# Earlier start of the gate/up projection: new PSUM bank table and re-interleaved tensor, vector and scalar engine schedules

A Trainium2 kernel in raw Bass, reviewed for correctness before it was run.

## The reference

~~~python
import numpy as np
import jax
import jax.numpy as jnp
def _softmax(x, axis=-1):
    return jax.nn.softmax(x, axis=axis)
def _gelu(x):
    return jax.nn.gelu(x, approximate=True)
def _silu(x):
    return jax.nn.silu(x)
def _sigmoid(x):
    return jax.nn.sigmoid(x)
def _layernorm(x, axis=-1, eps=1e-05):
    m = jnp.mean(x, axis=axis, keepdims=True)
    v = jnp.var(x, axis=axis, keepdims=True)
    return (x - m) / jnp.sqrt(v + eps)
def _scatter_add(tgt, idx, src, axis=0):
    return tgt.at[idx].add(src)
def _segment_sum(src, seg, n):
    return jax.ops.segment_sum(src, seg, n)
kernel_name = 'mk_xattn_ffn_d2_seqx_r8_f9e1e2'
def setup_inputs(seed: int=0):
    np.random.seed(seed)
    _w = jnp.asarray
    def _rec_inputs():
        import jax
        import jax.numpy as jnp
        _rk = jax.random.key(seed)
        x = -0.000125 + 0.9999 * jax.random.normal(jax.random.fold_in(_rk, 1), (8, 128, 256), jnp.float32)
        _lenS = 128 - jax.random.randint(jax.random.fold_in(_rk, 7), (8,), 0, max(1, 128 // 4) + 1, jnp.int32)
        _lenS2 = 128 - jax.random.randint(jax.random.fold_in(_rk, 8), (8,), 0, max(1, 128 // 4) + 1, jnp.int32)
        _ctx_2048P = jax.random.normal(jax.random.fold_in(_rk, 11), (8, 16, 256), jnp.float32)
        _ctx_2048c = jax.random.dirichlet(jax.random.fold_in(_rk, 511), 0.3 * jnp.ones((16,), jnp.float32), (8, 128))
        _ctx_2048t = jnp.einsum('bsk,bkd->bsd', _ctx_2048c, _ctx_2048P)
        _ctx_2048t = _ctx_2048t * jax.lax.rsqrt(jnp.mean(jnp.square(_ctx_2048t)) + 1e-12) * 0.953939
        ctx_2048 = -1.52775e-05 + 0.999936 * (_ctx_2048t + 0.3 * jax.random.normal(jax.random.fold_in(_rk, 611), (8, 128, 256), jnp.float32))
        return (x, ctx_2048)
    x, ctx_2048 = _rec_inputs()
    def _L0_xattn_setup():
        import jax, jax.numpy as jnp
        import numpy as np
        B, DIM1, DIM2, LATENT, T = (16, 128, 128, 64, 256)
        LN_EPS = 1e-05
        key = jax.random.key(seed)
        ks = jax.random.split(key, 8)
        def xavier(k, shape):
            fan_out, fan_in = shape
            std = float(np.sqrt(2.0 / (fan_in + fan_out)))
            return jax.random.normal(k, shape, dtype=jnp.float32) * std
        return {'input1': jax.random.normal(ks[0], (B, DIM1, T), dtype=jnp.float32), 'input2': jax.random.normal(ks[1], (B, DIM2, T), dtype=jnp.float32), 'theta_w': xavier(ks[2], (LATENT, DIM2)), 'theta_b': jnp.zeros((LATENT,), jnp.float32), 'phi_w': xavier(ks[3], (LATENT, DIM1)), 'phi_b': jnp.zeros((LATENT,), jnp.float32), 'g_w': xavier(ks[4], (LATENT, DIM1)), 'g_b': jnp.zeros((LATENT,), jnp.float32), 'ln_gamma': jnp.ones((LATENT, T), jnp.float32), 'ln_beta': jnp.zeros((LATENT, T), jnp.float32), 'out_w': xavier(ks[5], (DIM2, LATENT)), 'out_b': jnp.zeros((DIM2,), jnp.float32)}
    _L0_xattn_all = _L0_xattn_setup()
    _L0_xattn_in = {k: v for k, v in _L0_xattn_all.items() if k in ('theta_w', 'theta_b', 'phi_w', 'phi_b', 'g_w', 'g_b', 'ln_gamma', 'ln_beta', 'out_w', 'out_b')}
    del _L0_xattn_all
    def _L0_ffn_setup():
        import jax, jax.numpy as jnp
        import numpy as np
        ACT_BITS = 8
        EPS = 1e-05
        def act_quant(x, bits=ACT_BITS):
            qb = float(2 ** (bits - 1))
            scale = qb / jnp.clip(jnp.max(jnp.abs(x), axis=-1, keepdims=True), EPS)
            xq = jnp.clip(jnp.round(x * scale), -qb, qb - 1) / scale
            return x + jax.lax.stop_gradient(xq - x)
        def weight_quant(w):
            scale = 1.0 / jnp.clip(jnp.mean(jnp.abs(w)), EPS)
            wq = jnp.clip(jnp.round(w * scale), -1.0, 1.0) / scale
            return w + jax.lax.stop_gradient(wq - w)
        def fwht(x):
            shape = x.shape
            n = shape[-1]
            x = x.reshape(-1, n)
            h = 1
            while h < n:
                x = x.reshape(-1, n // (2 * h), 2, h)
                a, b = (x[..., 0, :], x[..., 1, :])
                x = jnp.stack([a + b, a - b], axis=-2).reshape(-1, n)
                h *= 2
            return (x * (1.0 / np.sqrt(n)).astype(np.float32)).reshape(shape)
        def bitlinear(x, w):
            return jnp.einsum('bsh,oh->bso', act_quant(x), weight_quant(w))
        def h_bitlinear(x, w):
            return jnp.einsum('bsh,oh->bso', act_quant(fwht(x)), weight_quant(w))
        key = jax.random.key(seed)
        k1, k2, k3, k4 = jax.random.split(key, 4)
        H, I = (256, 1024)
        B, S = (4, 256)
        std_in = 1.0 / np.sqrt(H)
        std_mid = 1.0 / np.sqrt(I)
        return {'x': jax.random.normal(k1, (B, S, H), dtype=jnp.float32), 'w_gate': jax.random.normal(k2, (I, H), dtype=jnp.float32) * std_in, 'w_up': jax.random.normal(k3, (I, H), dtype=jnp.float32) * std_in, 'w_down': jax.random.normal(k4, (H, I), dtype=jnp.float32) * std_mid}
    _L0_ffn_all = _L0_ffn_setup()
    _L0_ffn_in = {k: v for k, v in _L0_ffn_all.items() if k in ('w_gate', 'w_up', 'w_down')}
    del _L0_ffn_all
    def _L1_xattn_setup():
        import jax, jax.numpy as jnp
        import numpy as np
        D_MODEL = 256
        NUM_HEADS = 16
        HEAD_DIM = D_MODEL // NUM_HEADS
        def _fq_sym(x, axis):
            s = jnp.max(jnp.abs(x), axis=axis, keepdims=True) / 127.0
            s = jnp.maximum(s, 1e-08)
            q = jnp.clip(jnp.round(x / s), -127.0, 127.0) * s
            return x + jax.lax.stop_gradient(q - x)
        def _fq_unsigned(x, axis):
            s = jnp.max(x, axis=axis, keepdims=True) / 255.0
            s = jnp.maximum(s, 1e-08)
            q = jnp.clip(jnp.round(x / s), 0.0, 255.0) * s
            return x + jax.lax.stop_gradient(q - x)
        key = jax.random.key(seed)
        ks = jax.random.split(key, 8)
        B, N, M, C = (2, 256, 64, D_MODEL)
        return {'x': jax.random.normal(ks[0], (B, N, C), jnp.float32), 'cond': jax.random.normal(ks[1], (B, M, C), jnp.float32), 'Wq': jax.random.normal(ks[2], (C, C), jnp.float32) * 0.02, 'bq': jnp.zeros((C,), jnp.float32), 'Wkv': jax.random.normal(ks[3], (C, 2 * C), jnp.float32) * 0.02, 'bkv': jnp.zeros((2 * C,), jnp.float32), 'Wp': jax.random.normal(ks[4], (C, C), jnp.float32) * 0.02, 'bp': jnp.zeros((C,), jnp.float32)}
    _L1_xattn_all = _L1_xattn_setup()
    _L1_xattn_in = {k: v for k, v in _L1_xattn_all.items() if k in ('Wq', 'bq', 'Wkv', 'bkv', 'Wp', 'bp')}
    del _L1_xattn_all
    def _L1_ffn_setup():
        import jax, jax.numpy as jnp
        import numpy as np
        B, S, D, F = (4, 256, 256, 1024)
        EPS = 1e-05
        def activation_quant(x):
            scale = 127.0 / jnp.clip(jnp.max(jnp.abs(x), axis=-1, keepdims=True), EPS, None)
            return jnp.clip(jnp.round(x * scale), -128.0, 127.0) / scale
        def weight_quant(w):
            scale = 1.0 / jnp.clip(jnp.mean(jnp.abs(w)), EPS, None)
            return jnp.clip(jnp.round(w * scale), -1.0, 1.0) / scale
        def bitlinear(x, w, b):
            xq = activation_quant(x)
            wq = weight_quant(w)
            return jnp.einsum('bsd,fd->bsf', xq, wq) + b
        def layernorm(x, gamma, beta):
            mu = jnp.mean(x, axis=-1, keepdims=True)
            var = jnp.var(x, axis=-1, keepdims=True)
            return (x - mu) * jax.lax.rsqrt(var + EPS) * gamma + beta
        key = jax.random.key(seed)
        ks = jax.random.split(key, 7)
        return {'x': jax.random.normal(ks[0], (B, S, D), dtype=jnp.float32), 'w1': jax.random.normal(ks[1], (F, D), dtype=jnp.float32) * D ** (-0.5), 'b1': jax.random.normal(ks[2], (F,), dtype=jnp.float32) * 0.01, 'gamma': jnp.ones((F,), dtype=jnp.float32), 'beta': jnp.zeros((F,), dtype=jnp.float32), 'w2': jax.random.normal(ks[3], (D, F), dtype=jnp.float32) * F ** (-0.5), 'b2': jax.random.normal(ks[4], (D,), dtype=jnp.float32) * 0.01}
    _L1_ffn_all = _L1_ffn_setup()
    _L1_ffn_in = {k: v for k, v in _L1_ffn_all.items() if k in ('w1', 'b1', 'gamma', 'beta', 'w2', 'b2')}
    del _L1_ffn_all
    return {'x': x, 'ctx_2048': ctx_2048, 'L0_xattn_theta_w': _L0_xattn_in['theta_w'], 'L0_xattn_theta_b': _L0_xattn_in['theta_b'], 'L0_xattn_phi_w': _L0_xattn_in['phi_w'], 'L0_xattn_phi_b': _L0_xattn_in['phi_b'], 'L0_xattn_g_w': _L0_xattn_in['g_w'], 'L0_xattn_g_b': _L0_xattn_in['g_b'], 'L0_xattn_ln_gamma': _L0_xattn_in['ln_gamma'], 'L0_xattn_ln_beta': _L0_xattn_in['ln_beta'], 'L0_xattn_out_w': _L0_xattn_in['out_w'], 'L0_xattn_out_b': _L0_xattn_in['out_b'], 'L0_ffn_w_gate': _L0_ffn_in['w_gate'], 'L0_ffn_w_up': _L0_ffn_in['w_up'], 'L0_ffn_w_down': _L0_ffn_in['w_down'], 'L1_xattn_Wq': _L1_xattn_in['Wq'], 'L1_xattn_bq': _L1_xattn_in['bq'], 'L1_xattn_Wkv': _L1_xattn_in['Wkv'], 'L1_xattn_bkv': _L1_xattn_in['bkv'], 'L1_xattn_Wp': _L1_xattn_in['Wp'], 'L1_xattn_bp': _L1_xattn_in['bp'], 'L1_ffn_w1': _L1_ffn_in['w1'], 'L1_ffn_b1': _L1_ffn_in['b1'], 'L1_ffn_gamma': _L1_ffn_in['gamma'], 'L1_ffn_beta': _L1_ffn_in['beta'], 'L1_ffn_w2': _L1_ffn_in['w2'], 'L1_ffn_b2': _L1_ffn_in['b2']}
def reference(x, ctx_2048, L0_xattn_theta_w, L0_xattn_theta_b, L0_xattn_phi_w, L0_xattn_phi_b, L0_xattn_g_w, L0_xattn_g_b, L0_xattn_ln_gamma, L0_xattn_ln_beta, L0_xattn_out_w, L0_xattn_out_b, L0_ffn_w_gate, L0_ffn_w_up, L0_ffn_w_down, L1_xattn_Wq, L1_xattn_bq, L1_xattn_Wkv, L1_xattn_bkv, L1_xattn_Wp, L1_xattn_bp, L1_ffn_w1, L1_ffn_b1, L1_ffn_gamma, L1_ffn_beta, L1_ffn_w2, L1_ffn_b2):
    import jax
    import jax.numpy as jnp
    def _L0_xattn_ref(input1, input2, theta_w, theta_b, phi_w, phi_b, g_w, g_b, ln_gamma, ln_beta, out_w, out_b):
        import jax, jax.numpy as jnp
        import numpy as np
        B, DIM1, DIM2, LATENT, T = (16, 128, 128, 64, 256)
        LN_EPS = 1e-05
        theta_x = jnp.einsum('ld,bdt->btl', theta_w, input2) + theta_b
        phi_x = jnp.einsum('ld,bdt->blt', phi_w, input1) + phi_b[:, None]
        scores = jnp.einsum('btl,bls->bts', theta_x, phi_x)
        p = jax.nn.softmax(scores, axis=-1)
        g_x = jnp.einsum('ld,bdt->btl', g_w, input1) + g_b
        t_x = jnp.einsum('bts,bsl->blt', p, g_x)
        mu = jnp.mean(t_x, axis=(1, 2), keepdims=True)
        var = jnp.var(t_x, axis=(1, 2), keepdims=True)
        h = (t_x - mu) * jax.lax.rsqrt(var + LN_EPS) * ln_gamma + ln_beta
        h = jax.nn.relu(h)
        w_t = jnp.einsum('ol,blt->bot', out_w, h) + out_b[None, :, None]
        return w_t + input2
    def _L0_ffn_ref(x, w_gate, w_up, w_down):
        import jax, jax.numpy as jnp
        import numpy as np
        ACT_BITS = 8
        EPS = 1e-05
        def act_quant(x, bits=ACT_BITS):
            qb = float(2 ** (bits - 1))
            scale = qb / jnp.clip(jnp.max(jnp.abs(x), axis=-1, keepdims=True), EPS)
            xq = jnp.clip(jnp.round(x * scale), -qb, qb - 1) / scale
            return x + jax.lax.stop_gradient(xq - x)
        def weight_quant(w):
            scale = 1.0 / jnp.clip(jnp.mean(jnp.abs(w)), EPS)
            wq = jnp.clip(jnp.round(w * scale), -1.0, 1.0) / scale
            return w + jax.lax.stop_gradient(wq - w)
        def fwht(x):
            shape = x.shape
            n = shape[-1]
            x = x.reshape(-1, n)
            h = 1
            while h < n:
                x = x.reshape(-1, n // (2 * h), 2, h)
                a, b = (x[..., 0, :], x[..., 1, :])
                x = jnp.stack([a + b, a - b], axis=-2).reshape(-1, n)
                h *= 2
            return (x * (1.0 / np.sqrt(n)).astype(np.float32)).reshape(shape)
        def bitlinear(x, w):
            return jnp.einsum('bsh,oh->bso', act_quant(x), weight_quant(w))
        def h_bitlinear(x, w):
            return jnp.einsum('bsh,oh->bso', act_quant(fwht(x)), weight_quant(w))
        gate = bitlinear(x, w_gate)
        up = bitlinear(x, w_up)
        intermediate = jax.nn.silu(gate) * up
        return h_bitlinear(intermediate, w_down)
    def _L1_xattn_ref(x, cond, Wq, bq, Wkv, bkv, Wp, bp):
        import jax, jax.numpy as jnp
        import numpy as np
        D_MODEL = 256
        NUM_HEADS = 16
        HEAD_DIM = D_MODEL // NUM_HEADS
        def _fq_sym(x, axis):
            s = jnp.max(jnp.abs(x), axis=axis, keepdims=True) / 127.0
            s = jnp.maximum(s, 1e-08)
            q = jnp.clip(jnp.round(x / s), -127.0, 127.0) * s
            return x + jax.lax.stop_gradient(q - x)
        def _fq_unsigned(x, axis):
            s = jnp.max(x, axis=axis, keepdims=True) / 255.0
            s = jnp.maximum(s, 1e-08)
            q = jnp.clip(jnp.round(x / s), 0.0, 255.0) * s
            return x + jax.lax.stop_gradient(q - x)
        B, N, C = x.shape
        H, hd = (NUM_HEADS, HEAD_DIM)
        q = (x @ Wq + bq).reshape(1, B * N, H, hd)
        kv = (cond @ Wkv + bkv).reshape(1, -1, 2, H, hd)
        k, v = (kv[:, :, 0], kv[:, :, 1])
        scale = 1.0 / np.sqrt(hd).astype(np.float32)
        q = jnp.transpose(q * scale, (0, 2, 1, 3))
        k = jnp.transpose(k, (0, 2, 1, 3))
        v = jnp.transpose(v, (0, 2, 1, 3))
        q = _fq_sym(q, axis=-1)
        k = _fq_sym(k, axis=-1)
        v = _fq_sym(v, axis=2)
        attn = jnp.einsum('bhqd,bhkd->bhqk', q, k)
        attn = jax.nn.softmax(attn.astype(jnp.float32), axis=-1)
        attn = _fq_unsigned(attn, axis=-1)
        out = jnp.einsum('bhqk,bhkd->bhqd', attn, v)
        out = jnp.transpose(out, (0, 2, 1, 3)).reshape(B, N, C)
        return out @ Wp + bp
    def _L1_ffn_ref(x, w1, b1, gamma, beta, w2, b2):
        import jax, jax.numpy as jnp
        import numpy as np
        B, S, D, F = (4, 256, 256, 1024)
        EPS = 1e-05
        def activation_quant(x):
            scale = 127.0 / jnp.clip(jnp.max(jnp.abs(x), axis=-1, keepdims=True), EPS, None)
            return jnp.clip(jnp.round(x * scale), -128.0, 127.0) / scale
        def weight_quant(w):
            scale = 1.0 / jnp.clip(jnp.mean(jnp.abs(w)), EPS, None)
            return jnp.clip(jnp.round(w * scale), -1.0, 1.0) / scale
        def bitlinear(x, w, b):
            xq = activation_quant(x)
            wq = weight_quant(w)
            return jnp.einsum('bsd,fd->bsf', xq, wq) + b
        def layernorm(x, gamma, beta):
            mu = jnp.mean(x, axis=-1, keepdims=True)
            var = jnp.var(x, axis=-1, keepdims=True)
            return (x - mu) * jax.lax.rsqrt(var + EPS) * gamma + beta
        h = bitlinear(x, w1, b1)
        h = jax.nn.gelu(h, approximate=False)
        h = layernorm(h, gamma, beta)
        return bitlinear(h, w2, b2)
    x = x + _L0_xattn_ref(_layernorm(x, axis=-1), ctx_2048, L0_xattn_theta_w, L0_xattn_theta_b, L0_xattn_phi_w, L0_xattn_phi_b, L0_xattn_g_w, L0_xattn_g_b, L0_xattn_ln_gamma, L0_xattn_ln_beta, L0_xattn_out_w, L0_xattn_out_b)
    x = x + _L0_ffn_ref(_layernorm(x, axis=-1), L0_ffn_w_gate, L0_ffn_w_up, L0_ffn_w_down)
    x = x + _L1_xattn_ref(_layernorm(x, axis=-1), ctx_2048, L1_xattn_Wq, L1_xattn_bq, L1_xattn_Wkv, L1_xattn_bkv, L1_xattn_Wp, L1_xattn_bp)
    x = x + _L1_ffn_ref(_layernorm(x, axis=-1), L1_ffn_w1, L1_ffn_b1, L1_ffn_gamma, L1_ffn_beta, L1_ffn_w2, L1_ffn_b2)
    return x
_drawn_inputs = setup_inputs
def setup_inputs(seed=0):
    import zlib
    import numpy as np
    out = dict(_drawn_inputs(seed))
    spreads = {'L0_xattn_theta_b': (0.0, 0.1),
     'L0_xattn_phi_b': (0.0, 0.8),
     'L0_xattn_g_b': (0.0, 0.1),
     'L0_xattn_ln_gamma': (1.0, 0.2),
     'L0_xattn_ln_beta': (0.0, 0.1),
     'L0_xattn_out_b': (0.0, 0.1),
     'L1_xattn_bq': (0.0, 0.8),
     'L1_xattn_bkv': (0.0, 0.331),
     'L1_xattn_bp': (0.0, 0.1),
     'L1_ffn_gamma': (1.0, 0.2),
     'L1_ffn_beta': (0.0, 0.1)}
    factors = {'L1_xattn_Wq': 8.0, 'L1_xattn_Wkv': 4.055, 'L1_ffn_b1': 5.009, 'L1_ffn_b2': 8.0}
    for name, (base, spread) in spreads.items():
        noise = np.random.default_rng([zlib.crc32(name.encode()), seed]).standard_normal(out[name].shape)
        drawn = base * np.exp(spread * noise) if base else spread * noise
        out[name] = jnp.asarray(drawn.astype(out[name].dtype))
    for name, factor in factors.items():
        out[name] = (out[name] * factor).astype(out[name].dtype)
    return out
~~~

## The kernel before

This version passed the check below.

Parts that the change does not touch are left out, as marked.

~~~python
from contextlib import ExitStack
import numpy as np
import concourse.bass as bass
from concourse import mybir
ALU = mybir.AluOpType
ACT = mybir.ActivationFunctionType
AX = mybir.AxisListType
F32 = mybir.dt.float32
BF16 = mybir.dt.bfloat16
I16 = mybir.dt.int16
U8 = mybir.dt.uint8
I32 = mybir.dt.int32
F16 = mybir.dt.float16
P = 128
T = 8
NP = T // 2
D = 256
F = 1024
HF = F // 2
FC = F // P
L = 64
H = 16
HD = D // H
NK = T * P
SLOT = 64
EPS = 1e-5
QMIN = 1e-8
LN255 = float(np.log(255.0))
FP16_UNIT = 2.0 ** 24
SHIFT = 128.0
B_STEPS = 7
B_PIECES = 4
B_FIRST = 36
A_FIRST = 120
U = T * H
MOVE_LAG = 2
TR_LAG = 3
AV_LAG = 7
O_LAG = 7
AV_PAUSE = 2
E_RING = 8
R_RING = 10
ON_TENSOR = (1, 4, 12, 15)
T_BANK, D_BANK, N_BANK, Q_BANK = 4, 5, 7, 6
LATE_Q = {11: 5, 14: 6, 17: 7}
FIRST_ATTENDED = {9: (0, 1), 10: (2, 3), 11: (4,), 12: (5,), 13: (6,)}
W2_SUMS = 18
SUM_LAG = 3
PROJ_LAG = 14
O_OUT_LAG = 8
O_TR_LAG = 9
O_PROJ_LAG = 12
TOKEN_BANKS = (0, 1, 1, 7)
LAST_BANKS = (1, 2)
WIDE_BANK = (4, 2)
PAIR_BANK = (0, 2, 4, 6)
CTX_BANK = (6, 7, 6, 7)
K_BANK, K_TR_BANK, V_BANK, V_TR_BANK = 1, 3, 5, 7
SUM_BANK, SCALE_BANK, XQ_BANK = 0, 2, 4
GATE_BANKS = (4, 5, 0, 1)
UP_BANKS = (6, 7, 2, 3)
ROWS = ["bq", "bk", "bp", "b2"]
WIDE_ROWS = ["b1", "gamma", "beta"]
def projected_at(u):
    t, r = divmod(u - PROJ_LAG, H)
    return t - 1 if r == 0 and 1 <= t < T else None
def boundary_at(u, lag):
    t, r = divmod(u - lag, H)
    return t - 1 if r == 0 and 1 <= t < T else None
def by_tensor(w):
    return w >= H and w % H in ON_TENSOR
def turned_by_tensor(w):
    return sum(by_tensor(i) for i in range(w + 1))
def turned_by_dma(w):
    return sum(not by_tensor(i) for i in range(w % R_RING, w + 1, R_RING))
def attended_at(u):
    if u >= U:
        return [u - AV_LAG]
    if u < H - 2:
        return list(FIRST_ATTENDED.get(u, ()))
    last = H + AV_LAG
    out = []
    for w in range(max(0, u - last), u):
        t, h = divmod(w, H)
        held = t >= 1 and h < 2 * AV_PAUSE
        if (H * t + AV_LAG + AV_PAUSE + h // 2 if held else w + AV_LAG) == u:
            out.append(w)
    return out
def build(nc, x, ctx_in, att_w, out_w, gam_bet, cols, ident, hada, blk, rows, wide_rows, w_gate, w_up, w_down,
          wq, wkv, wp, w1, w2, out):
    with ExitStack() as stack:
        def sb(name, shape, dt=F32):
            return stack.enter_context(nc.sbuf_tensor(name, shape, dt))
        def sem(name):
            return stack.enter_context(nc.semaphore(name))
        xs = sb("xs", [P, T, D])
        cx = sb("cx", [P, T, D])
        xc = sb("xc", [P, T, D])
        x1 = sb("x1", [P, T, D])
        xn = sb("xn", [P, T, D])
# ... lines 101 to 120 left out
        stage = sb("stage", [P, 2, 2 * F])
        tern = sb("tern", [P, 5, 2 * F], BF16)
        wint = sb("wint", [P, 2 * F], I16)
        wsum = sb("wsum", [P, 5])
# ... lines 125 to 149 left out
        thph = rb[:, 10240:12288].rearrange("p (j n) -> p j n", j=NP)
        inter = rb[:, 0:8192].rearrange("p (v c n) -> p v c n", v=2, c=FC)
        mixed = rb[:, 8192:12288].rearrange("p (c n) -> p c n", c=FC)
        mixes = [ra[:, 4096:8192].rearrange("p (c n) -> p c n", c=FC), mixed]
        xn3T = rb[:, 2048:4096].rearrange("p (c n) -> p c n", c=2)
        esc = [rb[:, 8192 + 512 * b:8704 + 512 * b].bitcast(I16) for b in range(E_RING)]
        rT = [tern[:, b // 2, 1024 * (b % 2):1024 * (b % 2) + 1024].bitcast(F16) for b in range(6)]
        rT += [stage[:, 1, 512 * b:512 * b + 512].bitcast(F16) for b in range(R_RING - 6)]
        q4 = [rb[:, 4096 + 1024 * b:5120 + 1024 * b].bitcast(BF16) for b in range(2)]
# ... lines 159 to 208 left out
        ps = stack.enter_context(nc.psum_tensor("ps", [P, 8 * 512], F32))
# ... lines 210 to 274 left out
        def tokens(n):
            return x16[:, n % 2, :] if n < NP else xq4[:, n - NP, :]
        def mixing(hf, level):
            src = (inter[:, hf, :, :], mixed, inter[:, hf, :, :])[level]
            dst = (mixed, inter[:, hf, :, :], mixes[hf])[level]
# ... lines 280 to 333 left out
        def _(pool):
# ... lines 335 to 400 left out
            ln_and_shift(3)
            pool.wait_ge(g_scaled, 2 * FC)
            nc.gpsimd.memset(sB[:, :], 0.0).then_inc(y_zero, 1)
            pool.wait_ge(mixed_to, 3)
            nc.gpsimd.memset(rb[:, 0:2048], 0.0).then_inc(qz_zero, 1)
# ... lines 406 to 428 left out
            def b1_part(step, piece):
                c = slice(D * piece, D * piece + D)
                x, y = bwork[:, 0, :], bwork[:, 1, :]
                if step == 0:
                    pool.wait_ge(ld_wide, 16)
                    pool.wait_ge(w_tern, 5)
                    ins = nc.gpsimd.tensor_copy(bpart[:, c], rowv["b1"][:, c])
                elif step in (1, 4):
# ... lines 437 to 445 left out
            def inverse_part(step, tiles):
                if step == 0:
                    pool.wait_ge(tok_inv, NP + tiles.stop // 2)
                    pool.wait_ge(w_scale, W1 + 1)
                    link(nc.gpsimd.tensor_scalar(isd[:, tiles], amr[:, tiles], wrec[:, W1:W1 + 1], 127.0, ALU.mult, ALU.mult))
                if step == 1:
# ... lines 452 to 525 left out
        def _(act):
            A = nc.scalar.activation
# ... lines 528 to 555 left out
            def w_sums(i):
                act.wait_ge(ld_w[i], 16)
                A(tern[:, i, :], wslot(i), ACT.Abs, accum_out=wsum[:, i:i + 1]).then_inc(w_abs, 1)
            def w_round(i):
                act.wait_ge(w_scale, i + 1)
                if i >= 1:
                    act.wait_ge(w_tern, i)
                A(wint[:, :], wslot(i), ACT.Identity, scale=wrec[:, i:i + 1]).then_inc(w_int, 1)
            def ctxT_out(j):
# ... lines 565 to 567 left out
            def k_high(j):
                act.wait_ge(k_hat, j + 1)
                if j >= 2:
                    act.wait_ge(k_tr, 2 * (j - 1))
# ... lines 572 to 574 left out
            def kT_out(t):
                act.wait_ge(k_tr, t + 1)
                A(kT[:, :, P * t:P * t + P], bank16(K_TR_BANK).rearrange("p (j n) -> p j n", j=H // 2),
                  ACT.Copy).then_inc(k_tr_sb, 1)
            def vT_out(c, hf):
                act.wait_ge(v_ps, 2 * c + hf + 1)
                A(vT[:, c, 512 * hf:512 * hf + 512], bank(V_BANK), ACT.Identity,
                  bias=col[:, 4 + c:5 + c]).then_inc(v_sb, 1)
            def v_round(c):
                act.wait_ge(v_inv, c + 1)
# ... lines 585 to 587 left out
            def v_out(c):
                act.wait_ge(v_tr, c + 1)
                A(vq[:, :, P * c:P * c + P], bank(V_TR_BANK).bitcast(I16).rearrange("p (t n) -> p t n", t=T),
                  ACT.Identity, bias=unshift[:, :]).then_inc(v_tr_sb, 1)
            def relu(j):
                act.wait_ge(a_aff, j + 1)
# ... lines 594 to 609 left out
            def x1T_out(j):
                act.wait_ge(xq_tr, j + 1)
                A(xqT[:, :, D * j:D * j + D],
                  bank(XQ_BANK)[:, 0:D].bitcast(I16).rearrange("p (c n) -> p c n", c=2),
                  ACT.Identity, bias=unshift[:, :]).then_inc(xq_tr_sb, 1)
            def sB_out(j):
                act.wait_ge(sb_ps, j + 1)
                A(sB[:, D * j:D * j + D], bank(SCALE_BANK)[:, 0:D], ACT.Identity,
                  scale=wmean[:, GATE:GATE + 1]).then_inc(sb_done, 1)
            def silu(n):
                act.wait_ge(g_scaled, n + 1)
                if n >= 2:
                    act.wait_ge(gu_out, n - 1)
                A(sl[:, n % 2, :], gs[:, n % 2, :], ACT.Silu).then_inc(g_silu, 1)
            def y_round(t):
                act.wait_ge(y_scale, t + 1)
# ... lines 626 to 651 left out
            tx_out(2)
            exps(3)
            kT_out(1)
            x1_normalise(0)
            vT_out(0, 0)
            k_high(1)
            pT_out(3)
            relu(1)
            x1_round(0)
            vT_out(0, 1)
            tx_out(3)
            kT_out(2)
            relu(2)
            x1_normalise(1)
            w_round(0)
            kT_out(3)
            v_round(0)
            k_high(2)
            vT_out(1, 0)
            sB_out(0)
            v_out(0)
            x1_round(1)
            vT_out(1, 1)
            w_round(1)
            kT_out(4)
            x1_normalise(2)
            relu(3)
            v_round(1)
            kT_out(5)
            sB_out(1)
            k_high(3)
            x1T_out(0)
            v_out(1)
            x1T_out(1)
            x1_round(2)
            x1_normalise(3)
            kT_out(6)
            sB_out(2)
            x1T_out(2)
            x1_round(3)
            kT_out(7)
            sB_out(3)
            x1T_out(3)
            for n in range(2 * FC):
                silu(n)
                if n in (3, 7):
                    w_sums(2 if n == 3 else 3)
            def n_out(j):
                act.wait_ge(n_tr, j + 1)
                A(xn3T[:, :, D * j:D * j + D], bank(N_BANK).rearrange("p (c n) -> p c n", c=2),
                  ACT.Copy).then_inc(n_tr_sb, 1)
            def x2_normalise(j):
                act.wait_ge(ln_rstd, 2 * NP + j + 1)
                for t in (2 * j, 2 * j + 1):
                    ins = A(xn[:, t, :], x2[:, t, :], ACT.Identity, bias=nmr[:, t:t + 1], scale=rstd[:, 2, t:t + 1])
                ins.then_inc(ln_by_act, 1)
            def q_copies(j):
                act.wait_ge(q_int, j + 1)
                if j >= 2:
                    act.wait_ge(q_tr, 2 * (j - 1))
                for i in range(2):
                    A(q4[j % 2][:, F * i:F * i + F].rearrange("p (a s d) -> p a s d", s=4, d=HD),
                      ki[:, D * i:D * i + D].rearrange("p (a d) -> p a d", d=HD).unsqueeze(2).to_broadcast([P, H, 4, HD]),
                      ACT.Copy).then_inc(q_four, 1)
            def yT_out(t):
                act.wait_ge(y_tr, t + 1)
                if t >= 2:
                    act.wait_ge(dn_ps, t - 1)
                A(yTi[:, t % 2, :], bank(T_BANK).bitcast(I32), ACT.Copy).then_inc(y_tr_sb, 1)
            def qT_out(t):
                act.wait_ge(q_tr, t + 1)
                A(qT[:, t, :, :], bank16(N_BANK).rearrange("p (j n) -> p j n", j=H // 2),
                  ACT.Copy).then_inc(q_tr_sb, 1)
            def o_out(t):
                act.wait_ge(o_tr, t + 1)
                if t >= 2:
                    act.wait_ge(p_ps, t - 1)
                A(oT[:, t % 2, :, :], bank(7)[:, 0:D].rearrange("p (c n) -> p c n", c=2),
                  ACT.Copy).then_inc(o_tr_sb, 1)
            def move(w):
# ... lines 732 to 735 left out
            def attention(u):
                if u < U:
                    t, h = divmod(u, H)
                    act.wait_ge(s_bias, u + 1)
                    v = u - E_RING
# ... lines 741 to 751 left out
                tp = boundary_at(u, O_OUT_LAG)
                if tp is not None:
                    o_out(tp)
            y_round(0)
# ... lines 756 to 863 left out
        def _(dve):
            V = nc.vector
# ... lines 866 to 886 left out
            def a_maximum(j):
                dve.wait_ge(a_sc, j + 1)
                V.tensor_reduce(nmax[:, j, :], bank(PAIR_BANK[j], 2).rearrange("p (i n) -> p i n", i=4), AX.X,
                                ALU.max, negate=True).then_inc(a_max, 1)
            def a_normalise(j):
                dve.wait_ge(a_exp, j + 1)
# ... lines 893 to 918 left out
            def a_residual(j):
                dve.wait_ge(a_w, j + 1)
                dve.wait_ge(xc_set, j + 1)
                V.scalar_tensor_tensor(out=pair(x1, j), in0=bank(PAIR_BANK[j]).rearrange("p (b n) -> p b n", b=2),
                                       scalar=col[:, 3:4], in1=pair(xc, j), op0=ALU.add,
                                       op1=ALU.add).then_inc(a_x1, 1)
            def quantise_rows(psum, bias, factor, scale, out_i):
                link(V.tensor_tensor(kb.rearrange("p (b n) -> p b n", b=2), psum.rearrange("p (b n) -> p b n", b=2),
# ... lines 927 to 935 left out
            def k_quant(j):
# ... lines 937 to 945 left out
                V.tensor_tensor(kh.rearrange("p (a d) -> p a d", d=HD), ki.rearrange("p (a d) -> p a d", d=HD),
                                ks[:, :].unsqueeze(2).to_broadcast([P, 2 * H, HD]), ALU.mult).then_inc(k_hat, 1)
            def v_scale(c):
                dve.wait_ge(v_sb, 2 * c + 2)
                link(V.tensor_reduce(va[:, 0, c:c + 1], vT[:, c, :], AX.X, ALU.max, apply_absolute_value=True))
                link(V.tensor_scalar(va[:, 1, c:c + 1], va[:, 0, c:c + 1], 1.0 / 127.0, QMIN, ALU.mult, ALU.max))
                V.reciprocal(va[:, 2, c:c + 1], va[:, 1, c:c + 1]).then_inc(v_inv, 1)
            def w_scales(i):
                dve.wait_ge(w_tot, i + 1)
                b = bank((SUM_BANK, SUM_BANK, T_BANK, D_BANK, Q_BANK)[i])
                link(V.tensor_scalar(wmean[:, i:i + 1], b[:, i:i + 1], 1.0 / (D * F), EPS, ALU.mult, ALU.max))
                V.reciprocal(wrec[:, i:i + 1], wmean[:, i:i + 1]).then_inc(w_scale, 1)
            def w_clip(i):
                dve.wait_ge(w_int, i + 1)
                dst = tern[:, i, :].bitcast(F16) if i in (DOWN, W2) else tern[:, i, :]
                V.tensor_scalar(dst, wint[:, :], 1.0, -1.0, ALU.min, ALU.max).then_inc(w_tern, 1)
            def token_maxima(j, n):
                if n < NP:
# ... lines 964 to 970 left out
            def token_inverses(j, n):
# ... lines 972 to 976 left out
                else:
                    link(V.tensor_scalar(am[:, tj], am[:, tj], EPS, None, ALU.max))
                    ins = V.reciprocal(amr[:, tj], am[:, tj])
                    if n == 2 * NP - 1:
                        link(ins)
                        ins = V.tensor_scalar(amr127[:, tj], amr[:, tj], 127.0, None, ALU.mult)
                    ins.then_inc(tok_inv, 1)
            def token_round(j, n):
# ... lines 985 to 992 left out
            def token_clip(n):
                dve.wait_ge(tok_int, n - NP + 1)
                V.tensor_scalar(tokens(n), xqi[:, n % 2, :], 127.0, None, ALU.min).then_inc(xq_done, 1)
            def xqT_out(j, n, b):
                dve.wait_ge(xq_tr, n + 1)
                V.tensor_copy(xqT[:, :, D * j:D * j + D], b.rearrange("p (c n) -> p c n", c=2)).then_inc(xq_tr_sb, 1)
            def token_scales(j):
                tj = slice(2 * j, 2 * j + 2)
                if j >= 1:
                    dve.wait_ge(sb_ps, j)
                for i in range(2):
                    ins = V.tensor_scalar(diag[:, i, :], idf[:, :], sd[:, 2 * j + i:2 * j + i + 1], None, ALU.mult)
                ins.then_inc(d_diag, 1)
            def token_factors():
                dve.wait_ge(w_scale, UP + 1)
                V.tensor_scalar(fac, sd, wmean[:, UP:UP + 1], 1.0 / 32.0, ALU.mult, ALU.mult).then_inc(tok_fac, 1)
                dve.wait_ge(tok_fac, 1)
            def x1_statistics(j):
                dve.wait_ge(a_x1, j + 1)
                ln_statistics(1, j, x1)
            def x1_scales(j):
                token_maxima(j, j)
                token_inverses(j, j)
# ... lines 1016 to 1038 left out
            a_variance(0)
            a_affine(0)
            a_moments(1)
            a_maximum(3)
            a_moments(2)
            a_variance(1)
            a_residual(0)
            x1_statistics(0)
            a_normalise(3)
            k_quant(1)
            a_affine(1)
            x1_scales(0)
            a_variance(2)
            token_scales(0)
            a_residual(1)
            x1_statistics(1)
            a_affine(2)
            a_moments(3)
            w_scales(0)
            v_scale(0)
            k_quant(2)
            a_residual(2)
            x1_statistics(2)
            x1_scales(1)
            a_variance(3)
            w_scales(1)
            token_scales(1)
            w_clip(0)
            v_scale(1)
            a_affine(3)
            w_clip(1)
            k_quant(3)
            a_residual(3)
            x1_statistics(3)
            x1_scales(2)
            token_scales(2)
            x1_scales(3)
            token_scales(3)
            token_factors()
            def g_scale(n):
                hf, c = divmod(n, FC)
                dve.wait_ge(gu_ps, n + 1)
                dve.wait_ge(sb_done, 2 * hf + 2)
                if n >= 2:
                    dve.wait_ge(g_silu, n - 1)
                V.tensor_tensor(gs[:, n % 2, :], bank(GATE_BANKS[n % 4]), sB[:, 512 * hf:512 * hf + 512],
                                ALU.mult).then_inc(g_scaled, 1)
            def gu_product(n):
                hf, c = divmod(n, FC)
                dve.wait_ge(g_silu, n + 1)
                if n == 0:
                    dve.wait_ge(k_tr, T)
                    dve.wait_ge(v_tr, 2)
                V.tensor_tensor(inter[:, hf, c, :], bank(UP_BANKS[n % 4]), sl[:, n % 2, :], ALU.mult).then_inc(gu_out, 1)
            def mix(hf, level, op):
                n = 3 * hf + level
                if op == 0 and level == 0:
                    dve.wait_ge(gu_out, FC * (hf + 1))
                if op == 0 and n >= 1:
                    dve.wait_ge(mixed_to, n)
                src, dst = mixing(hf, level)
                if op == 0:
                    V.tensor_tensor(dst[:, :, 0], src[:, :, 0], src[:, :, 1], ALU.add)
                else:
                    V.tensor_tensor(dst[:, :, 1], src[:, :, 0], src[:, :, 1], ALU.subtract).then_inc(mixed_to, 1)
            for n in range(2 * FC + 2):
                if n < 2 * FC:
                    g_scale(n)
                if n >= 2:
                    gu_product(n - 2)
                if n in (FC + 1, FC + 4, FC + 7):
                    mix(0, (n - FC) // 3, 0)
                if n in (FC + 2, FC + 5, FC + 8):
                    mix(0, (n - FC - 1) // 3, 1)
            def y_scales(t):
                dve.wait_ge(y_ps, t + 1)
                c = slice(t, t + 1)
                link(V.tensor_reduce(ymx[:, c], bank(2 * (t % 2), 2), AX.X, ALU.max, apply_absolute_value=True))
                link(V.tensor_scalar(ycl[:, c], ymx[:, c], fac[:, c], EPS, ALU.mult, ALU.max))
                V.tensor_scalar(ydq[:, c], ycl[:, c], wmean[:, DOWN:DOWN + 1], FP16_UNIT / 128.0, ALU.mult, ALU.mult)
                link(V.reciprocal(yrc[:, c], ycl[:, c]))
                V.tensor_scalar(yqs[:, c], yrc[:, c], fac[:, c], 128.0, ALU.mult, ALU.mult).then_inc(y_scale, 1)
            def y_residual(t):
                dve.wait_ge(dn_ps, t + 1)
                V.scalar_tensor_tensor(out=x2[:, t, :], in0=bank(D_BANK)[:, 0:D], scalar=ydq[:, t:t + 1],
                                       in1=x1[:, t, :], op0=ALU.mult, op1=ALU.add).then_inc(x2_done, 1)
            def q_quant4(j):
                dve.wait_ge(q_ps, j + 1)
                if j >= 1:
                    dve.wait_ge(q_four, 2 * j)
                quantise_rows(bank(Q_BANK), rowv["bq"], 0.25, sq[:, 2 * j:2 * j + 2, :].rearrange("p t h -> p (t h)"),
                              ki).then_inc(q_int, 1)
            def scale_wp():
                dve.wait_ge(ld_qpw, 32)
                for k in range(2):
                    ins = V.tensor_scalar(wps[:, k, :], wps[:, k, :], va[:, 1, k:k + 1], FP16_UNIT, ALU.mult, ALU.mult)
                ins.then_inc(wp_set, 1)
            def o_sums(t):
                dve.wait_ge(s_exp, H * t + H)
                if t >= 1:
                    dve.wait_ge(o_norm, t)
                V.reciprocal(er[:, :], es[:, t % 2, :]).then_inc(o_inv, 1)
            def o_scale(t):
                dve.wait_ge(s_av, H * t + H)
                dve.wait_ge(o_inv, t + 1)
                V.tensor_tensor(osb[:, t, :].rearrange("p (h d) -> p h d", h=H),
# ... lines 1145 to 1154 left out
            def attention(u):
                if u < U:
                    dve.wait_ge(s_ps, u + 1)
                    if u >= 3:
                        dve.wait_ge(s_bias, u - 2)
                    V.tensor_reduce(nm[:, u % 3:u % 3 + 1], bank(2 * (u % 3), 2), AX.X, ALU.max,
                                    negate=True).then_inc(s_max, 1)
                if u >= H + O_LAG and (u - O_LAG) % H == 0:
                    o_scale((u - O_LAG) // H - 1)
                if H + SUM_LAG <= u < U and (u - SUM_LAG) % H == 0:
                    o_sums((u - SUM_LAG) // H - 1)
                if projected_at(u) is not None:
                    o_residual(projected_at(u))
                for step in range(2, 9):
                    tl = projected_at(u - step)
                    if tl is None or tl % 2 == 0:
                        continue
                    j = tl // 2
# ... lines 1173 to 1189 left out
            def down_correction():
                dve.wait_ge(c1_ps, 1)
                V.tensor_scalar(corr1[0:1, :], bank(D_BANK)[0:1, 0:D], -SHIFT / FP16_UNIT, None, ALU.mult).then_inc(c1_sb, 1)
            def w2_correction():
                dve.wait_ge(c2_ps, 1)
                V.tensor_scalar(corr2[0:1, :], bank(N_BANK)[0:1, 0:D], -SHIFT / FP16_UNIT, None, ALU.mult).then_inc(c2_sb, 1)
            mix(1, 0, 0)
            mix(1, 0, 1)
# ... lines 1198 to 1251 left out
            def f_scales(t):
# ... lines 1253 to 1257 left out
                link(V.tensor_reduce(ymx[:, c], hw[t], AX.X, ALU.max, apply_absolute_value=True))
                V.tensor_scalar(ycl[:, c], ymx[:, c], 1.0 / 127.0, EPS / 127.0, ALU.mult, ALU.max).then_inc(f_limit, 1)
                dve.wait_ge(f_limit, t + 1)
                V.reciprocal(yrc[:, c], ycl[:, c]).then_inc(f_scale, 1)
# ... lines 1262 to 1324 left out
        def _(pe):
            M = nc.tensor.matmul
            TR = nc.tensor.transpose
# ... lines 1328 to 1393 left out
            def token_transposes(j, n, b):
                pe.wait_ge(xq_done, n + 1)
                if n == 0:
                    pe.wait_ge(a_x1, 3)
                elif n < NP:
                    pe.wait_ge(xq_tr_sb, n)
                for c in range(2):
                    for i in range(2):
# ... lines 1402 to 1404 left out
            def gate_scale(j):
                pe.wait_ge(d_diag, j + 1)
                if j == 0:
                    pe.wait_ge(a_x1, 2)
                else:
                    pe.wait_ge(sb_done, j)
                for i in range(2):
                    ins = M(bank(SCALE_BANK)[:, P * i:P * i + P], ones[:, :], diag[:, i, :], start=True, stop=True)
                ins.then_inc(sb_ps, 1)
            def ctx_transposes(j):
# ... lines 1415 to 1422 left out
                ins.then_inc(c_t, 1)
            def v_project(c, hf):
                pe.wait_ge(ld_kvw, 16)
                pe.wait_ge(c_t_sb, NP)
                if c + hf == 0:
                    pe.wait_ge(a_pT_sb, 3)
                else:
                    pe.wait_ge(v_sb, 2 * c + hf)
                for k in range(2):
                    ins = M(bank(V_BANK), wkvs[:, k, D + P * c:D + P * c + P],
                            ctxT[:, k, 512 * hf:512 * hf + 512], start=(k == 0), stop=(k == 1))
                ins.then_inc(v_ps, 1)
            def v_transposes(c):
# ... lines 1436 to 1439 left out
                else:
                    pe.wait_ge(v_tr_sb, 1)
                for t in range(T):
                    ins = TR(half_bank(V_TR_BANK)[:, P * t:P * t + P], v16[:, c, P * t:P * t + P], idh[:, :])
                ins.then_inc(v_tr, 1)
            def k_project(j):
                pe.wait_ge(ld_kvw, 16)
# ... lines 1447 to 1451 left out
                else:
                    pe.wait_ge(k_hat, j)
                for i in range(2):
                    t = 2 * j + i
# ... lines 1456 to 1465 left out
            def k_transposes(t):
# ... lines 1467 to 1470 left out
                else:
                    pe.wait_ge(k_tr_sb, t)
                head_transposes(t, k3[(t // 2) % 2], bank16(K_TR_BANK), k_tr)
            def w_total(i, b):
# ... lines 1475 to 1495 left out
            prob_transposes(2)
            average(0)
            attend1(1)
            k_transposes(0)
            scores1(3)
            attend1(2)
            k_transposes(1)
            average(1)
            project_out(0)
            k_project(1)
            average(2)
            v_project(0, 0)
            prob_transposes(3)
            v_project(0, 1)
            project_out(1)
            attend1(3)
            k_transposes(2)
            pe.wait_ge(a_x1, 1)
            w_total(0, bank(SUM_BANK))
            k_project(2)
            k_transposes(3)
            average(3)
            project_out(2)
            pe.wait_ge(w_scale, 1)
            w_total(1, bank(SUM_BANK))
            v_project(1, 0)
            gate_scale(0)
            v_transposes(0)
            v_project(1, 1)
            k_transposes(4)
            k_project(3)
            k_transposes(5)
            gate_scale(1)
            project_out(3)
            v_transposes(1)
            token_transposes(0, 0, half_bank(XQ_BANK)[:, 0:512])
            token_transposes(1, 1, half_bank(XQ_BANK)[:, 0:512])
            gate_scale(2)
            k_transposes(6)
            token_transposes(2, 2, half_bank(XQ_BANK)[:, 0:512])
            k_transposes(7)
            gate_scale(3)
            token_transposes(3, 3, half_bank(XQ_BANK)[:, 0:512])
            def gate_up(n):
                hf, c = divmod(n, FC)
                if n == 0:
                    pe.wait_ge(xq_tr_sb, NP)
                    pe.wait_ge(a_x1, NP)
                if n == 1:
                    pe.wait_ge(v_sb, 4)
                    pe.wait_ge(v_tr_sb, 2)
                if n == 2:
                    pe.wait_ge(sb_done, NP)
                    pe.wait_ge(w_scale, 2)
                if n == 3:
                    pe.wait_ge(k_hat, NP)
                    pe.wait_ge(k_tr_sb, T)
                if n >= 4:
                    pe.wait_ge(gu_out, n - 3)
                for w, b in ((GATE, GATE_BANKS), (UP, UP_BANKS)):
                    for k in range(2):
                        ins = M(bank(b[n % 4]), tern[:, w, F * k + P * c:F * k + P * c + P],
                                xqT[:, k, 512 * hf:512 * hf + 512], start=(k == 0), stop=(k == 1))
                ins.then_inc(gu_ps, 1)
            def hadamard(t):
                hf = t // 4
                if t % 4 == 0:
                    pe.wait_ge(mixed_to, 3 * (hf + 1))
                if t >= 2:
                    pe.wait_ge(y_int, t - 1)
                for c in range(FC):
                    ins = M(bank(2 * (t % 2), 2)[:, P * c:P * c + P], mixes[hf][:, c, P * (t % 4):P * (t % 4) + P],
                            h128[:, :], start=True, stop=True)
                ins.then_inc(y_ps, 1)
            def column_sums(i, b, done):
                pe.wait_ge(w_tern, i + 1)
                pe.wait_ge(shift_set, 1)
                w = tern[:, i, :].bitcast(F16)
                for c in range(FC):
                    ins = M(bank(b)[0:1, 0:D], one16[:, 0:1], w[:, D * c:D * c + D], start=(c == 0), stop=(c == FC - 1))
                ins.then_inc(done, 1)
            def y_transposes(t):
                pe.wait_ge(y_int, t + 1)
                if t >= 1:
                    pe.wait_ge(y_tr_sb, t)
                for c in range(FC):
                    ins = TR(half_bank(T_BANK)[:, P * c:P * c + P], y16[:, t % 2, P * c:P * c + P], idh[:, :])
                ins.then_inc(y_tr, 1)
            def y_down(t):
                b = bank(D_BANK)[:, 0:D]
                w = tern[:, DOWN, :].bitcast(F16)
                pe.wait_ge(y_tr_sb, t + 1)
                if t >= 1:
                    pe.wait_ge(x2_done, t)
                else:
                    pe.wait_ge(c1_sb, 1)
                M(b, one16[0:1, :], corr1[0:1, :], start=True, stop=False)
                for c in range(FC):
                    ins = M(b, yT16[:, t % 2, P * c:P * c + P], w[:, D * c:D * c + D], start=False, stop=(c == FC - 1))
                ins.then_inc(dn_ps, 1)
            pe.wait_ge(w_tern, 2)
            for n in range(2 * FC):
                gate_up(n)
            pe.wait_ge(gu_out, 2 * FC - 2)
            w_total(DOWN, bank(T_BANK))
            w_total(W1, bank(D_BANK))
            in_n_bank = [0, 0]
            def n_bank_read():
                if in_n_bank[0] > 0:
                    pe.wait_ge(n_tr_sb, in_n_bank[0])
                if in_n_bank[1] > 0:
                    pe.wait_ge(q_tr_sb, in_n_bank[1])
            def n_transposes(j):
                pe.wait_ge(ln_by_act, NP + j + 1)
                n_bank_read()
                for c in range(2):
                    for i in range(2):
                        ins = TR(bank(N_BANK)[:, D * c + P * i:D * c + P * i + P], xn[:, 2 * j + i, P * c:P * c + P],
                                 idf[:, :])
                ins.then_inc(n_tr, 1)
                in_n_bank[0] += 1
            def q_project(j):
                pe.wait_ge(ld_qpw, 32)
                pe.wait_ge(n_tr_sb, j + 1)
                if j >= 1:
                    pe.wait_ge(q_int, j)
                else:
                    pe.wait_ge(w_scale, 5)
                for i in range(2):
                    t = 2 * j + i
                    for k in range(2):
                        ins = M(bank(Q_BANK)[:, D * i:D * i + D], xn3T[:, k, P * t:P * t + P], wqs[:, k, :],
                                start=(k == 0), stop=(k == 1))
                ins.then_inc(q_ps, 1)
            def q_transposes(t):
                n_bank_read()
                pe.wait_ge(q_four, t + 1)
                head_transposes(t, q4[(t // 2) % 2], bank16(N_BANK), q_tr)
                in_n_bank[1] += 1
            def scores(u):
                t, h = divmod(u, H)
                if h == 0:
                    pe.wait_ge(q_pad[t % 2], 32 * (t // 2 + 1))
# ... lines 1639 to 1643 left out
                if u >= 3:
                    pe.wait_ge(s_exp, u - 2)
                for hf in range(2):
                    ins = M(bank(2 * (u % 3) + hf), qz[t % 2][:, h // 2, h % 2, :], kT[:, h // 2, 512 * hf:512 * hf + 512],
                            start=True, stop=True)
                ins.then_inc(s_ps, 1)
            def round_transposes(u):
                t, h = divmod(u, H)
                pe.wait_ge(s_exp, u + 1)
                if t >= 1 and h + TR_LAG > O_TR_LAG:
# ... lines 1654 to 1660 left out
            def attend(u):
                t, h = divmod(u, H)
                if by_tensor(u):
                    pe.wait_ge(s_moved, turned_by_tensor(u))
# ... lines 1665 to 1690 left out
            def widen(t):
                pe.wait_ge(xq_tr_sb, NP + t // 2 + 1)
                pe.wait_ge(b_parts, B_PIECES)
                g = 0 if t < 4 else 1 + (t - 4) // 2
# ... lines 1695 to 1733 left out
            def f_down(t):
# ... lines 1735 to 1742 left out
                ins.then_inc(f_dn, 1)
            pe.wait_ge(g_scaled, 2 * FC)
            hadamard(0)
            pe.wait_ge(gu_out, 2 * FC)
            hadamard(1)
            pe.wait_ge(w_scale, 4)
            y_transposes(0)
            hadamard(2)
# ... lines 1751 to 1795 left out
            for u in range(9, U + AV_LAG):
# ... lines 1797 to 1821 left out
                if u == U + 2:
                    pe.wait_ge(w_tern, 5)
                    widen(0)
                if u == U + 3:
# ... lines 1826 to 1839 left out
            f_transposes(2)
            pe.wait_ge(xq_tr_sb, 2 * NP)
            pe.wait_ge(a_tr_sb, 3)
            f_down(1)
# ... lines 1844 to 1853 left out
def kernel(**inputs):
# ... lines 1855 to 1871 left out
    arrays = {
# ... lines 1873 to 1876 left out
        "cols": np.stack([twice(a["L0_xattn_theta_b"]), twice(a["L0_xattn_phi_b"]), twice(a["L0_xattn_g_b"]),
                          a["L0_xattn_out_b"], bv[:P], bv[P:], np.tile(first, 4), np.tile(second, 4)], axis=1),
# ... lines 1879 to 1892 left out
    args = [nc.dram_tensor(k, v.shape, mybir.dt.from_np(v.dtype), kind="ExternalInput").ap() for k, v in arrays.items()]
    out = nc.dram_tensor("out", (T, P, D), F32, kind="ExternalOutput").ap()
# ... lines 1895 to 1898 left out
~~~

## The change

The change starts the first four gate/up chunks before the last token transposes and scale broadcasts are done, so that the tensor engine does not idle at the end of the first attention phase. Those chunks read only the first half of the tokens, so they need only two of the four transposed token pairs. A per-chunk table `GATE_UP_BANKS` picks PSUM banks that are already free at each point, and `gate_held_by` derives the wait for a reused bank. The SiLU, scaling and product steps of the early chunks are woven into the scalar and vector streams to match.

~~~diff
--- before.py
+++ after.py
@@ -56,12 +56,14 @@
 PAIR_BANK = (0, 2, 4, 6)
 CTX_BANK = (6, 7, 6, 7)
 K_BANK, K_TR_BANK, V_BANK, V_TR_BANK = 1, 3, 5, 7
 SUM_BANK, SCALE_BANK, XQ_BANK = 0, 2, 4
-GATE_BANKS = (4, 5, 0, 1)
-UP_BANKS = (6, 7, 2, 3)
+GATE_UP_BANKS = ((5, 7), (0, 6), (5, 7), (0, 6), (1, 3), (5, 7), (4, 6), (0, 2),
+                 (1, 3), (5, 7), (4, 6), (0, 2), (1, 3), (5, 7), (4, 6), (0, 2))
 ROWS = ["bq", "bk", "bp", "b2"]
 WIDE_ROWS = ["b1", "gamma", "beta"]
+def gate_held_by(n):
+    return max((m for m in range(n) if set(GATE_UP_BANKS[m]) & set(GATE_UP_BANKS[n])), default=None)
 def projected_at(u):
     t, r = divmod(u - PROJ_LAG, H)
     return t - 1 if r == 0 and 1 <= t < T else None
 def boundary_at(u, lag):
@@ -684,16 +686,20 @@
             v_out(1)
             x1T_out(1)
             x1_round(2)
             x1_normalise(3)
+            silu(0)
             kT_out(6)
+            silu(1)
             sB_out(2)
             x1T_out(2)
             x1_round(3)
+            silu(2)
             kT_out(7)
+            silu(3)
             sB_out(3)
             x1T_out(3)
-            for n in range(2 * FC):
+            for n in range(4, 2 * FC):
                 silu(n)
                 if n in (3, 7):
                     w_sums(2 if n == 3 else 3)
             def n_out(j):
@@ -1071,26 +1077,24 @@
             a_residual(3)
             x1_statistics(3)
             x1_scales(2)
             token_scales(2)
-            x1_scales(3)
-            token_scales(3)
-            token_factors()
             def g_scale(n):
                 hf, c = divmod(n, FC)
                 dve.wait_ge(gu_ps, n + 1)
                 dve.wait_ge(sb_done, 2 * hf + 2)
                 if n >= 2:
                     dve.wait_ge(g_silu, n - 1)
-                V.tensor_tensor(gs[:, n % 2, :], bank(GATE_BANKS[n % 4]), sB[:, 512 * hf:512 * hf + 512],
+                V.tensor_tensor(gs[:, n % 2, :], bank(GATE_UP_BANKS[n][0]), sB[:, 512 * hf:512 * hf + 512],
                                 ALU.mult).then_inc(g_scaled, 1)
             def gu_product(n):
                 hf, c = divmod(n, FC)
                 dve.wait_ge(g_silu, n + 1)
-                if n == 0:
+                if n == 4:
+                    dve.wait_ge(v_tr, 2)
+                if n == FC:
                     dve.wait_ge(k_tr, T)
-                    dve.wait_ge(v_tr, 2)
-                V.tensor_tensor(inter[:, hf, c, :], bank(UP_BANKS[n % 4]), sl[:, n % 2, :], ALU.mult).then_inc(gu_out, 1)
+                V.tensor_tensor(inter[:, hf, c, :], bank(GATE_UP_BANKS[n][1]), sl[:, n % 2, :], ALU.mult).then_inc(gu_out, 1)
             def mix(hf, level, op):
                 n = 3 * hf + level
                 if op == 0 and level == 0:
                     dve.wait_ge(gu_out, FC * (hf + 1))
@@ -1100,13 +1104,21 @@
                 if op == 0:
                     V.tensor_tensor(dst[:, :, 0], src[:, :, 0], src[:, :, 1], ALU.add)
                 else:
                     V.tensor_tensor(dst[:, :, 1], src[:, :, 0], src[:, :, 1], ALU.subtract).then_inc(mixed_to, 1)
-            for n in range(2 * FC + 2):
+            g_scale(0)
+            g_scale(1)
+            x1_scales(3)
+            gu_product(0)
+            gu_product(1)
+            token_scales(3)
+            g_scale(2)
+            token_factors()
+            g_scale(3)
+            for n in range(4, 2 * FC + 2):
                 if n < 2 * FC:
                     g_scale(n)
-                if n >= 2:
-                    gu_product(n - 2)
+                gu_product(n - 2)
                 if n in (FC + 1, FC + 4, FC + 7):
                     mix(0, (n - FC) // 3, 0)
                 if n in (FC + 2, FC + 5, FC + 8):
                     mix(0, (n - FC - 1) // 3, 1)
@@ -1528,36 +1540,43 @@
             gate_scale(1)
             project_out(3)
             v_transposes(1)
             token_transposes(0, 0, half_bank(XQ_BANK)[:, 0:512])
+            def gate_up(n):
+                hf, c = divmod(n, FC)
+                if n == 0:
+                    pe.wait_ge(w_tern, 2)
+                    pe.wait_ge(xq_tr_sb, NP // 2)
+                    pe.wait_ge(v_sb, 4)
+                    pe.wait_ge(v_tr_sb, 2)
+                if n == 1:
+                    pe.wait_ge(a_x1, NP)
+                    pe.wait_ge(w_scale, 2)
+                if n == 4:
+                    pe.wait_ge(k_hat, NP)
+                    pe.wait_ge(k_tr_sb, T)
+                if n == 6:
+                    pe.wait_ge(xq_tr_sb, NP)
+                if n == 7:
+                    pe.wait_ge(sb_done, NP)
+                if gate_held_by(n) is not None:
+                    pe.wait_ge(gu_out, gate_held_by(n) + 1)
+                for w, b in zip((GATE, UP), GATE_UP_BANKS[n]):
+                    for k in range(2):
+                        ins = M(bank(b), tern[:, w, F * k + P * c:F * k + P * c + P],
+                                xqT[:, k, 512 * hf:512 * hf + 512], start=(k == 0), stop=(k == 1))
+                ins.then_inc(gu_ps, 1)
             token_transposes(1, 1, half_bank(XQ_BANK)[:, 0:512])
+            gate_up(0)
+            gate_up(1)
             gate_scale(2)
             k_transposes(6)
             token_transposes(2, 2, half_bank(XQ_BANK)[:, 0:512])
+            gate_up(2)
             k_transposes(7)
             gate_scale(3)
+            gate_up(3)
             token_transposes(3, 3, half_bank(XQ_BANK)[:, 0:512])
-            def gate_up(n):
-                hf, c = divmod(n, FC)
-                if n == 0:
-                    pe.wait_ge(xq_tr_sb, NP)
-                    pe.wait_ge(a_x1, NP)
-                if n == 1:
-                    pe.wait_ge(v_sb, 4)
-                    pe.wait_ge(v_tr_sb, 2)
-                if n == 2:
-                    pe.wait_ge(sb_done, NP)
-                    pe.wait_ge(w_scale, 2)
-                if n == 3:
-                    pe.wait_ge(k_hat, NP)
-                    pe.wait_ge(k_tr_sb, T)
-                if n >= 4:
-                    pe.wait_ge(gu_out, n - 3)
-                for w, b in ((GATE, GATE_BANKS), (UP, UP_BANKS)):
-                    for k in range(2):
-                        ins = M(bank(b[n % 4]), tern[:, w, F * k + P * c:F * k + P * c + P],
-                                xqT[:, k, 512 * hf:512 * hf + 512], start=(k == 0), stop=(k == 1))
-                ins.then_inc(gu_ps, 1)
             def hadamard(t):
                 hf = t // 4
                 if t % 4 == 0:
                     pe.wait_ge(mixed_to, 3 * (hf + 1))
@@ -1592,12 +1611,12 @@
                 M(b, one16[0:1, :], corr1[0:1, :], start=True, stop=False)
                 for c in range(FC):
                     ins = M(b, yT16[:, t % 2, P * c:P * c + P], w[:, D * c:D * c + D], start=False, stop=(c == FC - 1))
                 ins.then_inc(dn_ps, 1)
-            pe.wait_ge(w_tern, 2)
-            for n in range(2 * FC):
+            for n in range(4, 2 * FC):
                 gate_up(n)
             pe.wait_ge(gu_out, 2 * FC - 2)
+            pe.wait_ge(g_scaled, 2 * FC - 1)
             w_total(DOWN, bank(T_BANK))
             w_total(W1, bank(D_BANK))
             in_n_bank = [0, 0]
             def n_bank_read():
~~~

## The check

The check is the build for the chip, then a run in the instruction-level simulator with its race detector on. The run must end, and the outputs must be finite and agree with the reference within bounds. The ways it can end:

A. it passes
B. a data race: two accesses to the same memory (SBUF, PSUM or DRAM) that nothing orders, a PSUM bank conflict among them
C. a semaphore race: a wait that different increments can meet, or an increment or clear that is not ordered with a wait and can change what the wait sees
D. deadlock or hang: instructions wait on each other for ever, whether the build finds the cycle, the simulator stops, or the run times out
E. NaN or inf turns up in an output or on the way
F. wrong values: finite, but they differ from the reference by more than the check allows
G. a read of memory that was never written or still holds another tile's data, or an access out of bounds
H. the build refuses the kernel: no space, an operand or instruction that the hardware rules do not allow, or a check of the builder such as low-precision accumulation
I. the chip stops the program with an error

## The review, before the run

**Early chunks, PSUM.** Each chunk was checked for who last used its banks.
- Chunk 0 takes banks 5 and 7. `v_sb` 4 and `v_tr_sb` 2 cover the last readers of `V_BANK` and `V_TR_BANK`.
- Chunk 1 takes 0 and 6. `a_x1` NP and `w_scale` 2 cover the residual reads and the `SUM_BANK` reads.
- Chunk 4 takes 1 and 3, covered by `k_hat` NP and `k_tr_sb` T.
- Chunk 6 takes 4 and 6, covered by `xq_tr_sb` NP and `gu_out` 4.
- Chunk 7 takes 0 and 2, covered by `sb_done` NP and `gu_out` 4.

For reuse, `gate_held_by` gives 2→0, 3→1, 5→2, 6→3, 7→3, 8→4, and so on. `gu_product(m)` follows `g_scale(m)` through `g_silu`, so `gu_out` m+1 frees both banks. At the tail, chunk 14 holds (4, 6) and chunk 13 holds (5, 7). The new `pe.wait_ge(g_scaled, 2 * FC - 1)` therefore protects bank 4 before `w_total(DOWN, ...)`. The Hadamard products on banks 0 to 3 are covered by `g_scaled` 16 and `gu_out` 16.

**Early chunks, order between engines.**
- `silu(0)` needs `g_scale(0)`, which needs `gate_up(0)`. That needs `x1T_out(1)`, `v_out(1)` and `w_tern` 2, all earlier in their streams.
- `silu(1)` sits behind `kT_out(6)`, and `k_transposes(6)` needs nothing later.
- `gate_up(2)` needs `gu_out` 1, and `gate_scale(3)` needs `token_scales(3)` and `sB_out(2)`.
- `gate_up(3)` needs `gu_out` 2. `silu(3)`, `sB_out(3)` and `x1T_out(3)` then follow.

No cycle appears through chunk 15. `gu_product` runs once for each of 0..15: two early calls, then n−2 for n = 4..17.

**SBUF.** `xqT` for chunks 0–7 covers columns 0–511, which two `x1T_out` calls write. `inter` chunks 0–3 are `rb[:, 0:2048]`. The moved waits at n == 4 and n == FC suggest that the V and K scratch lies no lower than 2048 and 4096. The aliases of `gs` and `sl` are not visible, so a small race risk remains.

**Scalar loop: least trust.** The loop is now `for n in range(4, 2 * FC):`, but its body still holds `if n in (3, 7): w_sums(2 if n == 3 else 3)`. With FC = 8 the loop visits 4..15. The n == 3 trip was the one that issued `w_sums(2)`. The standalone `silu(3)` has no `w_sums(2)` beside it, and the diff adds none elsewhere. The sum of absolute values for DOWN is never computed, and one `w_abs` increment is gone.

Counting `w_abs`: before the change, `w_sums(0)` to `w_sums(3)` bring it to 4 before the Hadamard phase. Now 0, 1 and 3 bring it to 3. The body of `w_total` is not shown. A wait of `w_abs` >= i + 1 is the natural reading, since `w_sums` has `.then_inc(w_abs, 1)` and no other shown consumer.

- `w_total(DOWN)` wants 3 and is released by the wrong increment, that of `w_sums(3)`. It reads `wsum[:, 2:3]`, which nothing wrote, so the simulator supplies NaN.
- `w_total(W1)` wants 4 and stays at 3. The tensor engine stops there, ahead of `hadamard(0)`.
- The scalar engine's next work after its helper definitions is `y_round(0)`, which waits for `y_scale` 1. That needs `y_ps`, which comes from `hadamard(0)`.
- The remaining increment, `w_sums(4)`, must come later on the scalar engine. The fifth weight appears to reuse a two-slot staging area.

The tensor engine waits for the scalar engine and the scalar engine for the tensor engine, with `w_abs` at 3. This is the unsatisfiable set of waits that the Trainium skill's page "Debugging Trainium Hangs" gives first among kernel-level causes.

The open question is whether the simulator stops earlier, on the NaN operand of `w_total(DOWN)`. That would show as an uninitialised read or a NaN. Otherwise the run ends in a hang.

Chances: A 0.01, B 0.05, C 0.02, D 0.54, E 0.17, F 0.01, G 0.18, H 0.01, I 0.01.

Forecast: D.

## The result

The version read memory that it had not written, or went out of bounds.

~~~text
RuntimeError: Attempt to read data for sbuf tensor wsum (id: 32) accessed memory that's uninitialized
~~~

## The repair

A later version passed the same check. Against the failing version:

~~~diff
--- before.py
+++ after.py
@@ -694,20 +694,20 @@
             x1T_out(2)
             x1_round(3)
             silu(2)
             kT_out(7)
             silu(3)
             sB_out(3)
             x1T_out(3)
             for n in range(4, 2 * FC):
                 silu(n)
-                if n in (3, 7):
-                    w_sums(2 if n == 3 else 3)
+                if n in (4, 7):
+                    w_sums(2 if n == 4 else 3)
             def n_out(j):
                 act.wait_ge(n_tr, j + 1)
                 A(xn3T[:, :, D * j:D * j + D], bank(N_BANK).rearrange("p (c n) -> p c n", c=2),
                   ACT.Copy).then_inc(n_tr_sb, 1)
             def x2_normalise(j):
                 act.wait_ge(ln_rstd, 2 * NP + j + 1)
                 for t in (2 * j, 2 * j + 1):
                     ins = A(xn[:, t, :], x2[:, t, :], ACT.Identity, bias=nmr[:, t:t + 1], scale=rstd[:, 2, t:t + 1])
                 ins.then_inc(ln_by_act, 1)
~~~

## Why

The diff moved `silu(0)` to `silu(3)` out of the scalar engine's loop and placed them among the earlier calls. It then shortened the loop:

`for n in range(4, 2 * FC):`

The body kept its old test:

`if n in (3, 7):`
`w_sums(2 if n == 3 else 3)`

`FC` is `F // P` = 1024 / 128 = 8, so the loop visits n = 4 to 15. The trip n == 3 no longer exists. The trip n == 7 still does, and it issues `w_sums(3)`. Nothing else in the diff issues `w_sums(2)`; the standalone `silu(3)` is followed by `sB_out(3)`.

`w_sums(i)` writes one column of `wsum`, through `accum_out=wsum[:, i:i + 1]`, and adds one to `w_abs`. Without the call for i = 2, column 2 is never written and `w_abs` loses one increment. Index 2 is DOWN: `w_scales` takes its banks from `(SUM_BANK, SUM_BANK, T_BANK, D_BANK, Q_BANK)[i]`, and the tensor engine calls `w_total(DOWN, bank(T_BANK))`.

On the tensor engine the order is `pe.wait_ge(gu_out, 2 * FC - 2)`, then `pe.wait_ge(g_scaled, 2 * FC - 1)`, then `w_total(DOWN, ...)`, then `w_total(W1, ...)`. `gu_out` 14 needs `silu(13)`, which follows `w_sums(3)` on the scalar engine. By then `w_sums` has run for 0, 1 and 3, which brings `w_abs` to 3.

If `w_total(i)` waits for `w_abs` >= i + 1, the DOWN call is satisfied by the increment that belongs to `w_sums(3)`. It goes on to read the unwritten column. The simulator refuses that read: "Attempt to read data for sbuf tensor wsum (id: 32) accessed memory that's uninitialized".

The repair changes two lines. `if n in (4, 7):` and `w_sums(2 if n == 4 else 3)` attach the lost call to the first trip that the loop still makes. The sum for DOWN is now issued after `silu(4)` instead of after `silu(3)`, and still before `w_sums(3)`. Column 2 is written and the fourth increment of `w_abs` is back.

That cures the fault: the missing value is computed, not filled with a constant to quiet the check. Both changed lines belong to the cure. The repair leaves the bank table, `gate_held_by` and the moved waits as they were, and the repaired version passed with them.

The evidence does not settle three things:
- The message names the tensor but neither the instruction nor the column.
- The body of `w_total` is left out, so its wait and exact operand are inferred.
- What would have followed the bad read, including a stop of `w_total(W1)` at `w_abs` 4, was not run.

## On a chip

Yes. By the code, a chip without this check would build DOWN's scale from whatever bytes column 2 of `wsum` held, and an output built on that scale could not be trusted. If `w_total(W1)` waits for a fourth `w_abs`, the program would hang there before it gives an output, a case that the Trainium skill's page "Debugging Trainium Hangs" lists under unsatisfiable semaphore waits; this is not run.

## The review in hindsight

The review found the cause exactly: the loop that starts at 4, the test that still asks for 3, the lost `w_sums(2)` and the unwritten `wsum[:, 2:3]`. It chose D, and the result is G.

The step that went wrong is its ranking of two effects of one cause. It wrote that `w_total(DOWN)` "is released by the wrong increment" and reads a column "which nothing wrote, so the simulator supplies NaN". It then let the run continue to the wait of `w_total(W1)`. That treats the unwritten read as something the simulator carries along. The point was left as "The open question is whether the simulator stops earlier".

The code order answers more than the review took from it. `w_total(DOWN, bank(T_BANK))` stands directly before `w_total(W1, bank(D_BANK))` in the same engine's instruction stream. On the review's own count the first call passes its wait and the second does not, so the read is reached before the hang. The check lists a read of never-written memory as an ending of its own, so an end on that read (G, or E through its NaN) should have stood above D; the code alone does not say which of those two.

## What to carry to other kernels

When the first trips of a loop are peeled off, check every test on the loop variable inside the body: a side call tied to a peeled trip can vanish without a build error. Count each such call and the increments of its semaphore before and after the change. A missing producer does not always show as a stuck wait, because a later producer's increment can release the earlier consumer, which then reads data never written. When one cause has two effects on one engine, place them in that engine's order to see which comes first.
